# A change to a kernel

A Trainium2 kernel in raw Bass. Each change is traced through the code before it is run; then its result is given, and at the end why.

## The inputs

From the reference program:

~~~python
kernel_name = 'mk_flamingo_gated_d1_seqx_r8_68a506'
~~~

The reference program's inputs, by name, type and shape:

~~~text
x: float32 [8, 128, 256]
ctx_2048: float32 [8, 128, 256]
mask_Bx1x2048_fk1: float32 [8, 1, 256]
g_xattn: float32 [1]
g_ffn: float32 [1]
L0_xattn_Wq: float32 [128, 128]
L0_xattn_bq: float32 [128]
L0_xattn_Wk: float32 [128, 128]
L0_xattn_bk: float32 [128]
L0_xattn_Wv: float32 [128, 128]
L0_xattn_bv: float32 [128]
L0_ffn_W1: float32 [1024, 256]
L0_ffn_W2: float32 [256, 1024]
~~~

## The kernel

This version passes the check below. Parts that the changes do not touch are left out, as marked.

~~~python
from contextlib import ExitStack
import concourse.bass as bass
from concourse import mybir
F32 = mybir.dt.float32
BF16 = mybir.dt.bfloat16
F16 = mybir.dt.float16
ALU = mybir.AluOpType
ACT = mybir.ActivationFunctionType
AX_X = mybir.AxisListType.X
HD = 8
NEG_HI = 999424.0
NEG_LO = 576.0
EPS = 1e-5
ROUND = 1536.0
# ... lines 15 to 21 left out
def gated_block(nc, x, ctx_in, mask, g_xattn, g_ffn, Wq, bq, Wk, bk, Wv, bv, W1, W2, out):
    B, C, T = x.shape
    H = C // HD
    U = H // 2
    FF = W1.shape[0]
    PAIRS = B // 2
    SLOTS = B * U
    AHEAD = 7
    FC = FF // 128
    DC = T // 128
    PROBS = 4
    VEC = 3
    WN = FF * T
    VH = 32
    V_LEN = 2 * DC * H * VH
# ... lines 37 to 40 left out
    PIECES = 4
    with ExitStack() as ctx:
        def sb(name, shape, dt):
            return ctx.enter_context(nc.sbuf_tensor(name, shape, dt))
# ... lines 45 to 49 left out
        ps_max = psum("ps_max", [128, VEC, 512], F32)
        ps_pv = psum("ps_pv", [128, 512], F32)
        x_sb = sb("x_sb", [128, B, T], F32)
        c_sb = sb("c_sb", [128, B, T], F32)
        xn = sb("xn", [128, 2 * T], F32)
        mask_b = sb("mask_b", [128, B, T], F32)
        mask_t = sb("mask_t", [128, B, DC], F32)
        mask_s = sb("mask_s", [128, B, DC], F32)
# ... lines 58 to 62 left out
        bv_b = sb("bv_b", [128, 128], F32)
        gates = sb("gates", [128, 2], F32)
        tg = sb("tg", [128, 2], F32)
# ... lines 66 to 77 left out
        v_aug = sb("v_aug", [128, 2, V_LEN + VH], F32)
# ... lines 79 to 81 left out
        stats = sb("stats", [128, 2, 6], F32)
        mv = sb("mv", [128, 2, 2], F32)
        rstd = sb("rstd", [128, 2], F32)
# ... lines 85 to 87 left out
        nmx = sb("nmx", [128, 2, DC, H], F32)
        nm_rest = sb("nm_rest", [128, DC, U], F32)
        nm3 = sb("nm3", [128, 2, DC, NM], BF16)
        negm = sb("negm", [NM, 2, T], BF16)
        rec = sb("rec", [128, 2 * DC, U], F32)
        attT = sb("attT", [128, T], F32)
        wsum = sb("wsum", [128, 2], F32)
        wmean = sb("wmean", [128, 2], F32)
# ... lines 96 to 105 stand in the diff
        minus_mean2 = sb("minus_mean2", [128, 1], F32)
        y = sb("y", [128, T], F32)
# ... lines 108 to 147 stand in the diff
        def by_entry(table, late):
# ... lines 149 to 181 stand in the diff
        vec_order, vec_ends, exp_order = [], [], []
        for s in range(-AHEAD, LAST):
            if 0 <= s < SLOTS:
                exp_order.append(("exp", s))
            if s + AHEAD < SLOTS:
                vec_order += [("max", 2 * (s + AHEAD)), ("max", 2 * (s + AHEAD) + 1)]
                vec_ends += [("max", 2 * (s + AHEAD)), ("max", 2 * (s + AHEAD) + 1)]
# ... lines 189 to 192 left out
        vec_end = {u: n for n, u in enumerate(vec_ends)}
# ... lines 194 to 196 left out
        exp_bank = [ps_exp[:, n // 2, 512 * (n % 2):512 * (n % 2 + 1)] for n in range(4)]
# ... lines 198 to 212 left out
        def _(sp):
            sp.dma_start(x_sb[:, 0, :], x[0]).then_inc(S["ld_x0"], 16)
            sp.dma_start(wqkv[:, 1, :], Wk).then_inc(S["ld_wk"], 16)
            sp.dma_start(wqkv[:, 0, :], Wq).then_inc(S["ld_wq"], 16)
            def load_mask(b0, b1, done):
                sp.dma_start(mask_b[:, b0:b1, :].rearrange("p b t -> p (b t)"),
                             mask[b0:b1].rearrange("b o t -> o (b t)").to_broadcast([128, (b1 - b0) * T])).then_inc(done, 16)
            flat = mask.rearrange("b o t -> o (b t)")
            sp.dma_start(mrow[:, 0:2 * T], flat[:, 0:2 * T].to_broadcast([AUG, 2 * T])).then_inc(S["ld_mrow0"], 16)
            load_mask(0, 2, S["ld_mask0"])
            sp.dma_start(mflat[:], mask.rearrange("b o (c s) -> (b o c) s", s=128)).then_inc(S["ld_mflat"], 16)
            def aug_to_rows(p, cols, done):
                n = cols.stop - cols.start
                for o in (1, 0):
                    m = aug_m[:, o, p * 2 * T + cols.start:p * 2 * T + cols.stop].unsqueeze(1).to_broadcast([AUG, U, n])
                    sp.dma_start(rows[MASK_ROW::STEP, p % PLACES, :, o, cols], m).then_inc(done, 16)
                    c = aug_s[:, o, cols].unsqueeze(1).to_broadcast([AUG, U, n])
                    sp.dma_start(rows[SHIFT_ROW::STEP, p % PLACES, :, o, cols], c).then_inc(done, 16)
            def part_to_rows(queue, o, p, k, cols, done):
                for g, by in enumerate(SEGMENTS):
                    if by[o] == k:
                        queue.dma_start(rows[g::STEP, p % PLACES, :, o, cols], parts[:, o, k, cols]).then_inc(done, 16)
            first = slice(0, T)
            sp.wait_ge(S["first_hi"], 1)
            part_to_rows(sp, 1, 0, 0, first, S["entry0_rows"])
            sp.wait_ge(S["aug_set0"], 2)
            sp.wait_ge(S["dve_consts"], 2)
            aug_to_rows(0, first, S["entry0_rows"])
            sp.wait_ge(S["first_mid"], 1)
            part_to_rows(sp, 1, 0, 1, first, S["entry0_rows"])
            sp.wait_ge(S["first_low"], 1)
            part_to_rows(sp, 1, 0, 2, first, S["entry0_rows"])
# ... lines 245 to 250 stand in the diff
                k, o = n // 2, 1 - n % 2
                sp.wait_ge(S[("qk_hi", "qk_mid", "qk_low")[k]], 2 * p + 2 - o)
# ... lines 253 to 269 stand in the diff
                sp.dma_start(dst, negm[:, half, :]).then_inc(S["shift_in"], 16)
            for s in range(-AHEAD, LAST):
                for what, b in of_entry(PE_AT, s):
# ... lines 273 to 279 stand in the diff
                        sp.wait_ge(S["aug_set"], 2)
# ... lines 281 to 292 stand in the diff
                        sp.dma_start(out[b], x_sb[:, b, :]).then_inc(S["stored"], 16)
            sp.wait_ge(S["stored"], 16 * B)
        @block.gpsimd
        def _(pool):
            n = [0]
# ... lines 298 to 313 left out
            pool.wait_ge(S["ln_stats"], 1)
            inverse_std(mv[:, 0:1, 1], rstd[:, 0:1], minus_half[:, 0:1]).then_inc(S["rstd_ready"], 1)
            pool.wait_ge(S["ld_mrow0"], 16)
            pool.wait_ge(S["dve_consts"], 1)
            first = slice(0, T)
            second = slice(T, 2 * T)
            rest = slice(2 * T, B * T)
            def mask_rows(cols, done):
                nc.gpsimd.tensor_scalar(aug_m[:, 1, cols], mrow[:, cols], aug_by[:, 0:1], aug_by[:, 1:2],
                                        ALU.mult, ALU.add).then_inc(done, 1)
                nc.gpsimd.tensor_scalar(aug_m[:, 0, cols], mrow[:, cols], aug_by[:, 2:3], 0.0, ALU.mult, ALU.add).then_inc(done, 1)
            mask_rows(first, S["aug_set0"])
            pool.wait_ge(S["ln_stats"], 2)
            link(inverse_std(mv[:, 1:2, 1], rstd[:, 1:2], minus_half[:, 0:1]))
            link(nc.gpsimd.tensor_scalar(minus_mean[:, 1:2], mv[:, 1:2, 0], -1.0, 0.0, ALU.mult, ALU.add))
            nc.gpsimd.tensor_scalar(xn[:, T:2 * T], x_sb[:, 1, :], minus_mean[:, 1:2], rstd[:, 1:2],
                                    ALU.add, ALU.mult).then_inc(S["xn_ready"], 1)
            mask_rows(second, S["aug_set0"])
            def mask_qk(o, p):
# ... lines 333 to 340 stand in the diff
            def qk_rest(o, p):
                cols = pair_cols(p)
                pool.wait_ge(S["qk_hi"], 2 * p + 2 - o)
                nc.gpsimd.tensor_tensor(qk[:, o, cols], qk[:, o, cols], parts[:, o, 0, cols], ALU.subtract).then_inc(S["qk_rest"], 1)
# ... lines 345 to 359 left out
            pool.wait_ge(S["ld_mrow"], 16)
# ... lines 361 to 370 left out
            def pair_normalise(p):
                pool.wait_ge(S["ln_stats"], p + 2)
                if p == 1:
                    pool.wait_ge(S["second_q"], 1)
                    pool.wait_ge(S["first_q"], 1)
                else:
                    pool.wait_ge(S["exp_full"], exp_at[("q", p - 1)] + 1)
                link(inverse_std(mv[:, :, 1], rstd[:], minus_half[:]))
                link(nc.gpsimd.tensor_scalar(minus_mean[:], mv[:, :, 0], -1.0, 0.0, ALU.mult, ALU.add))
                for i in range(2):
                    ins = nc.gpsimd.tensor_scalar(xn[:, i * T:(i + 1) * T], x_sb[:, 2 * p + i, :], minus_mean[:, i:i + 1],
                                                  rstd[:, i:i + 1], ALU.add, ALU.mult)
# ... lines 383 to 389 stand in the diff
                nc.gpsimd.tensor_tensor(v, v, m.to_broadcast([128, 2 * DC, H, HD]), ALU.mult).then_inc(S["v_ready"], 1)
            def normalise_y(b):
                pool.wait_ge(S["ln2_stats"], b + 1)
                link(inverse_std(mv2[:, 1:2], rstd2[:], minus_half[:, 0:1]))
                link(nc.gpsimd.tensor_scalar(minus_mean2[:], mv2[:, 0:1], -1.0, 0.0, ALU.mult, ALU.add))
                nc.gpsimd.tensor_scalar(y[:], x_sb[:, b, :], minus_mean2[:], rstd2[:], ALU.add, ALU.mult).then_inc(S["y_ready"], 1)
            def quant_scale(at, floor, per):
                link(nc.gpsimd.tensor_scalar(at[1], at[0], floor, per, ALU.max, ALU.mult))
                link(nc.gpsimd.tensor_tensor(at[2], at[1], minus_one[:], ALU.pow))
            def quantise_y(b):
                at = [ys[:, b, i:i + 1] for i in range(4)]
                pool.wait_ge(S["y_max"], b + 1)
# ... lines 402 to 404 left out
                nc.gpsimd.tensor_scalar(yq[:], y[:], at[2], ROUND, ALU.mult, ALU.add).then_inc(S["yq_ready"], 1)
                pool.wait_ge(S["w_scaled"], 2)
                nc.gpsimd.tensor_scalar(at[3], at[1], half_mean[:], None, ALU.mult).then_inc(S["y_scale"], 1)
            def quantise_h(b):
                at = [hs[:, b, i:i + 1] for i in range(6)]
                step = ys[:, b, 3:4]
                pool.wait_ge(S["h_max"], 2 * b + 2)
                link(nc.gpsimd.tensor_scalar(at[0], at[0], at[5], step, ALU.max, ALU.mult))
                link(nc.gpsimd.tensor_scalar(at[1], at[0], 1e-5, None, ALU.max))
                link(nc.gpsimd.tensor_tensor(at[2], at[1], minus_one[:], ALU.pow))
# ... lines 415 to 426 stand in the diff
                    if what in ("mask_k", "mask_q"):
                        mask_qk("qk".index(what[-1]), i)
                    if what in ("rest_k", "rest_q"):
                        qk_rest("qk".index(what[-1]), i)
                    if what in ("low_k", "low_q"):
                        qk_low("qk".index(what[-1]), i)
                    if what == "v":
                        mask_v(i)
                    if what == "y" and i not in Y_ON_DVE:
                        normalise_y(i)
                    if what == "rstd":
                        pool.wait_ge(S["ln2_stats"], i + 1)
                        inverse_std(mv2[:, 1:2], rstd2[:], minus_half[:, 0:1]).then_inc(S["rstd2_ready"], 1)
# ... lines 440 to 446 left out
        def _(act):
            act.dma_start(c_sb[:, 0, :], ctx_in[0]).then_inc(ld_c[0], 16)
            for o, bvec in ((0, bq), (1, bk)):
                act.dma_start(bias_r[o:o + 1, :], bvec.rearrange("(o c) -> o c", o=1)).then_inc(S["ld_bias"], 16)
            act.dma_start(x_sb[:, 1, :], x[1]).then_inc(S["ld_x1"], 16)
            act.dma_start(c_sb[:, 1, :], ctx_in[1]).then_inc(ld_c[1], 16)
            act.dma_start(wqkv[:, 2, :], Wv).then_inc(S["ld_wv"], 16)
            for o, g in ((0, g_xattn), (1, g_ffn)):
                act.dma_start(gates[:, o:o + 1], g.rearrange("(o c) -> o c", o=1).to_broadcast([128, 1])).then_inc(S["ld_gates"], 16)
            act.dma_start(bv_b[:], bv.rearrange("(o c) -> o c", o=1).to_broadcast([128, 128])).then_inc(S["ld_bv"], 16)
            def first_part(o, k):
                act.wait_ge(S["first_rest" if k else "first_qk"], 2 - o)
                nc.scalar.activation(parts[:, o, k, 0:T], qk[:, o, 0:T], ACT.Copy).then_inc(S["first_mid" if k else "first_hi"], 1)
# ... lines 460 to 468 left out
            def add_bias(o, p):
                cols = pair_cols(p)
                if p == 0:
                    act.wait_ge(S["bias_ready"], 1)
                    act.wait_ge(S["second_q" if o == 0 else "second_k"], 1)
                    src = second_bank["qk"[o]]
                else:
# ... lines 476 to 478 left out
                    if p == 1:
                        act.wait_ge(S["first_low"], 2)
                    src = ps_exp[:, n % 2, 0:2 * T]
                nc.scalar.activation(qk[:, o, cols], src, ACT.Identity, bias=bias[:, o:o + 1]).then_inc(S["qk_evac"], 1)
# ... lines 483 to 500 left out
            act.wait_ge(S["ld_gates"], 32)
            nc.scalar.activation(tg[:], gates[:], ACT.Tanh).then_inc(S["tg_ready"], 1)
            def sum_weights(w):
                act.wait_ge(S["ld_w2"] if w else S["ld_w1"], 16 * PIECES)
                nc.scalar.activation(w_q[w][:], w_nat[w][:], ACT.Abs, accum_out=wsum[:, w:w + 1]).then_inc(S["w_sum"], 1)
            def round_weights(w):
                act.wait_ge(S["w_scaled"], 2)
                act.wait_ge(S["w_sum"], w + 1)
                nc.scalar.activation(w_q[w][:], w_nat[w][:], ACT.Copy, bias=ROUND,
                                     scale=wscale[:, w:w + 1]).then_inc(S["w_rounded"], 1)
            def copy_weights(w):
                n = exp_at[(("w_turn1", "w_turn2")[w], 0)]
                act.wait_ge(S["exp_full"], n + 1)
                for half in range(2):
                    src = ps_exp[:, n % 2, 512 * half:512 * (half + 1)].bitcast(F16)
                    if w == 0:
                        dst = w1T[:, :, :].rearrange("d k (c p) -> d c k p", c=FC)[:, 4 * half:4 * half + 4]
                        src = src.rearrange("d (c k p) -> d c k p", c=4, k=DC)
                    else:
# ... lines 520 to 525 stand in the diff
                elif b >= 1:
                    act.wait_ge(S["shift_in"], 16 * (2 * b - 2 + half))
                nc.scalar.activation(negm[:, half, :], ps_pv[0:NM, SHIFT_COL:SHIFT_COL + T // 2].bitcast(BF16),
                                     ACT.Copy).then_inc(S["shift_out"], 1)
                if b == 0 and half == 0:
                    act.wait_ge(S["shift_out"], 1)
                    act.dma_start(rows[SHIFT_ROW::2 * STEP, 0, 0:UQ, 0, 0:T], negm[:, 0, :]).then_inc(S["shift0_in"], 16)
            for s in range(-AHEAD, LAST):
# ... lines 534 to 542 left out
                if s % 4 == 1:
# ... lines 544 to 547 left out
                    for what, i in of_entry(PE_AT, s):
                        if what in ("shift0", "shift1"):
                            copy_shift(i, int(what[-1]))
                if s % 4 == 1 and 5 <= s < SLOTS + 2:
                    q = (s - 3) // 2
                    act.wait_ge(S["pv_done"], q + 1)
# ... lines 554 to 559 stand in the diff
                    if what in ("w_round1", "w_round2"):
                        round_weights(int(what[-1]) - 1)
                    if what in ("w_turn1", "w_turn2"):
                        copy_weights(int(what[-1]) - 1)
                    if what in ("k", "q"):
                        add_bias("qk".index(what), i)
                    if what in ("hi_k", "hi_q"):
                        cast_hi("qk".index(what[-1]), i)
                    if what in ("mid_k", "mid_q"):
                        cast_mid("qk".index(what[-1]), i)
                    if what == "y_turn":
                        act.wait_ge(S["y_turned"], i + 1)
                        if i >= 1:
                            act.wait_ge(S["vec_full"], vec_at[("up1", i - 1)] + 1)
                        nc.scalar.activation(yT[:], ps_pv[:, Y_COL:Y_COL + T // 2].bitcast(F16), ACT.Copy,
                                             bias=-ROUND).then_inc(S["y_out"], 1)
                    if what in ("up0", "up1"):
# ... lines 577 to 585 stand in the diff
                        if i >= 1:
                            act.wait_ge(S["vec_full"], vec_at[("down", i - 1)] + 1)
                        if i in H_ON_DVE:
                            act.wait_ge(S["h_half"], 1)
                            nc.scalar.activation(hT[:, 0:512], ps_exp[:, n % 2, 0:256].bitcast(F16), ACT.Copy,
                                                 bias=-ROUND).then_inc(S["h_half_out"], 1)
                            act.wait_ge(S["exp_full"], n + 1)
                            nc.scalar.activation(hT[:, 512:1024], ps_exp[:, n % 2, 512:768].bitcast(F16), ACT.Copy,
                                                 bias=-ROUND).then_inc(S["mix_out"], 1)
                        else:
                            act.wait_ge(S["exp_full"], n + 1)
                            nc.scalar.activation(hT[:], ps_exp[:, n % 2, 0:512].bitcast(F16), ACT.Copy,
                                                 bias=-ROUND).then_inc(S["mix_out"], 1)
        @block.vector
        def _(dve):
# ... lines 601 to 617 left out
            nc.vector.tensor_scalar(aug_by[:, 1:2], aug_by[:, 0:1], -1.0, None, ALU.mult).then_inc(S["dve_consts"], 1)
            link(nc.vector.memset(aug_s[:], 0.0))
            nc.vector.tensor_scalar(aug_s[:, 1, :], aug_s[:, 1, :], aug_by[:, 5:6], None, ALU.add).then_inc(S["dve_consts"], 1)
            dve.wait_ge(S["ld_x0"], 16)
            entry_stats(0, 0).then_inc(S["ln_stats"], 1)
            dve.wait_ge(S["ld_bias"], 32)
            nc.vector.tensor_copy(bias_p[:].rearrange("r (i d u) -> r i d u", i=2, u=U),
                                  bias_r[:].rearrange("r (u i d) -> r i d u", u=U, i=2)).then_inc(S["bias_row"], 1)
            def turn_projection(o):
                dve.wait_ge(S["turned_w"], (1, 0, 3)[o] + 1)
                src = turn_bank["qkv"[o]][:, 0:128]
                if o < 2:
                    src = src.rearrange("c (u i d) -> c i d u", u=U, i=2)
                    dst = wT[:, o, :].rearrange("c (i d u) -> c i d u", i=2, u=U)
                    nc.vector.tensor_scalar(dst, src, HD ** -0.5 if o == 0 else 1.0, None, ALU.mult).then_inc(S["w_turned"], 1)
                else:
                    nc.vector.tensor_copy(wT[:, 2, :], src).then_inc(S["w_turned"], 1)
            turn_projection(1)
            turn_projection(0)
            dve.wait_ge(S["rstd_ready"], 1)
            nc.vector.tensor_scalar(xn[:, 0:T], x_sb[:, 0, :], mv[:, 0, 0:1], rstd[:, 0:1],
                                    ALU.subtract, ALU.mult).then_inc(S["xn_ready"], 1)
            dve.wait_ge(S["turned_w"], 3)
            nc.vector.tensor_copy(bias[:, 1:2], turn_bank["bias"][:, 1:2])
            nc.vector.tensor_scalar(bias[:, 0:1], turn_bank["bias"][:, 0:1], HD ** -0.5, None, ALU.mult).then_inc(S["bias_ready"], 1)
            dve.wait_ge(S["bias_ready"], 1)
            dve.wait_ge(S["ld_mask0"], 16)
            def first_masked(o):
                dve.wait_ge(S["first_k" if o else "first_q"], 1)
                nc.vector.scalar_tensor_tensor(out=qk[:, o, 0:T], in0=first_bank["qk"[o]], scalar=bias[:, o:o + 1],
                                               in1=mask_b[:, 0, :], op0=ALU.add, op1=ALU.mult).then_inc(S["first_qk"], 1)
            def first_rest(o):
                dve.wait_ge(S["first_hi"], 2 - o)
                nc.vector.tensor_tensor(qk[:, o, 0:T], qk[:, o, 0:T], parts[:, o, 0, 0:T], ALU.subtract).then_inc(S["first_rest"], 1)
            def first_low(o):
                dve.wait_ge(S["first_mid"], 2 - o)
                nc.vector.tensor_tensor(parts[:, o, 2, 0:T], qk[:, o, 0:T], parts[:, o, 1, 0:T], ALU.subtract).then_inc(S["first_low"], 1)
# ... lines 655 to 657 left out
            dve.wait_ge(S["ld_x1"], 16)
# ... lines 659 to 661 left out
            nc.vector.bn_aggr(mv[:, 1, :], stats[:, 1, :]).then_inc(S["ln_stats"], 1)
            first_low(0)
            turn_projection(2)
            dve.wait_ge(S["mask_turned"], 1)
            nc.vector.tensor_copy(mask_t[:].rearrange("s b c -> s (b c)"), turn_bank["mask"][:, 0:B * DC]).then_inc(S["positions"], 1)
            for i in range(2):
                link(nc.vector.memset(v_aug[:, i], 0.0))
                ins = nc.vector.memset(v_aug[:, i, 16:16 + V_LEN].rearrange("s (n d) -> s n d", d=VH)[:, :, HD:HD + 1], 1.0)
                ins.then_inc(S["v_clear"], 1)
            def pair_stats(p):
                dve.wait_ge(S["ld_x2"] if p == 1 else S["ld_x_rest"], 16)
                dve.wait_ge(S["xn_ready"], p + 1)
# ... lines 674 to 695 stand in the diff
                dve.wait_ge(S["vec_full"], at + 1)
                nc.vector.tensor_reduce(nmx[:, b % 2, :, u // UQ * U + hh * UQ + u % UQ],
                                        ps_max[:, at % VEC, :].rearrange("t (c s) -> t c s", c=DC), AX_X,
                                        ALU.max, negate=True).then_inc(S["vec_out"], 1)
            def split_shift(b, half):
                dve.wait_ge(S["vec_out"], vec_end[("max", 2 * (U * b + UQ * (half + 1)) - 1)] + 1)
                dve.wait_ge(S["nm_clear"], 1)
                if b >= 1:
                    dve.wait_ge(S["shift_turned"], 2 * b - 1 + half)
                src = nmx[:, b % 2, :, U * half:U * (half + 1)].rearrange("t c (i u) -> t c i u", i=2)
                to = [nm3[:, half].rearrange("t c (i k u) -> t k c i u", i=2, k=SHIFTS)[:, k] for k in range(PARTS)]
# ... lines 707 to 711 left out
            def weight_scales():
                at = vec_at[("w_total", 0)]
                dve.wait_ge(S["vec_full"], at + 1)
                dve.wait_ge(S["tg_ready"], 1)
                nc.vector.tensor_scalar(wmean[:], ps_max[:, at % VEC, 0:2], 1.0 / float(WN), 1e-5, ALU.mult, ALU.max).then_inc(S["vec_out"], 1)
                dve.wait_ge(S["vec_out"], vec_end[("w_total", 0)] + 1)
# ... lines 718 to 720 left out
            def attention_out(b):
# ... lines 722 to 727 left out
                nc.vector.tensor_tensor(attT[:].rearrange("t (i h d) -> t i h d", i=2 * DC, h=U),
                                        o_ps[:, :, 0:U * HD].rearrange("t i (h d) -> t i h d", h=U),
                                        rec[:].unsqueeze(3).to_broadcast([128, 2 * DC, U, HD]),
                                        ALU.mult).then_inc(S["vec_out"], 1)
            def add_attention(b):
                at, end = vec_at[("back", b)], vec_end[("back", b)]
                dve.wait_ge(S["vec_full"], at + 1)
                nc.vector.tensor_tensor(x_sb[:, b, :], x_sb[:, b, :], ps_max[:, at % VEC, 0:T], ALU.add).then_inc(S["vec_out"], 1)
                dve.wait_ge(S["vec_out"], end + 1)
                if b >= 1:
                    dve.wait_ge(S["y_ready"], b)
                link(nc.vector.bn_stats(stats2[:], x_sb[:, b, :]))
                nc.vector.bn_aggr(mv2[:], stats2[:]).then_inc(S["ln2_stats"], 1)
            def y_max(b):
                dve.wait_ge(S["y_ready"], b + 1)
                nc.vector.tensor_reduce(ys[:, b, 0:1], y[:], AX_X, ALU.max, apply_absolute_value=True).then_inc(S["y_max"], 1)
            def normalise_y(b):
                dve.wait_ge(S["rstd2_ready"], Y_ON_DVE.index(b) + 1)
                nc.vector.tensor_scalar(y[:], x_sb[:, b, :], mv2[:, 0:1], rstd2[:], ALU.subtract, ALU.mult).then_inc(S["y_ready"], 1)
            def quantise_y(b):
                at = [ys[:, b, i:i + 1] for i in range(4)]
                dve.wait_ge(S["y_max"], b + 1)
# ... lines 750 to 752 left out
                nc.vector.tensor_scalar(yq[:], y[:], at[2], ROUND, ALU.mult, ALU.add).then_inc(S["yq_ready"], 1)
                nc.vector.tensor_scalar(at[3], at[1], half_mean[:], None, ALU.mult).then_inc(S["y_scale"], 1)
            def quantise_h(b):
                at = [hs[:, b, i:i + 1] for i in range(6)]
                step = ys[:, b, 3:4]
                dve.wait_ge(S["h_max"], 2 * b + 2)
                dve.wait_ge(S["y_scale"], b + 1)
                link(nc.vector.tensor_scalar(at[0], at[0], at[5], step, ALU.max, ALU.mult))
                link(nc.vector.tensor_scalar(at[1], at[0], 1e-5, None, ALU.max))
                link(nc.vector.reciprocal(at[2], at[1]))
                link(nc.vector.tensor_scalar(at[3], at[2], step, 127.0, ALU.mult, ALU.mult))
# ... lines 764 to 783 stand in the diff
            for s in range(-AHEAD, LAST):
# ... lines 785 to 790 stand in the diff
                    if what == "w_total":
                        weight_scales()
                    if what == "stats":
                        pair_stats(i)
                    if what == "v":
                        add_bias_v(i)
                    if what == "att":
                        attention_out(i)
                    if what == "back":
# ... lines 800 to 815 left out
        def _(pe):
# ... lines 817 to 819 left out
            def project_one(what, b, bank):
                if what == "k":
                    pe.wait_ge(ld_c[b], 16)
                    return nc.tensor.matmul(bank, wT[:, 1, :], c_sb[:, b, :], start=True, stop=True)
                pe.wait_ge(S["xn_ready"], b + 1)
# ... lines 825 to 828 left out
            pe.wait_ge(S["w_turned"], 1)
            project_one("k", 0, first_bank["k"]).then_inc(S["first_k"], 1)
            pe.wait_ge(S["bias_row"], 1)
            nc.tensor.transpose(turn_bank["bias"][:, 0:2], bias_p[:], ident[0:2, 0:2]).then_inc(S["turned_w"], 1)
            pe.wait_ge(S["w_turned"], 2)
            project_one("q", 0, first_bank["q"]).then_inc(S["first_q"], 1)
            turn_projection("v", "ld_wv")
            pe.wait_ge(S["ld_mflat"], 16)
            nc.tensor.transpose(turn_bank["mask"][:, 0:B * DC], mflat[:], ident[0:16, 0:16]).then_inc(S["mask_turned"], 1)
            project_one("k", 1, second_bank["k"]).then_inc(S["second_k"], 1)
            pe.wait_ge(S["w_turned"], 3)
            pe.wait_ge(S["positions"], 1)
            project_one("q", 1, second_bank["q"]).then_inc(S["second_q"], 1)
            def project(what, p, bank):
                if what != "q":
                    pe.wait_ge(ld_c[2 * p], 16)
                    pe.wait_ge(ld_c[2 * p + 1], 16)
                both = c_sb[:, 2 * p:2 * p + 2, :].rearrange("c b t -> c (b t)")
                if what == "q":
                    pe.wait_ge(S["xn_ready"], p + 2)
                    return nc.tensor.matmul(bank, wT[:, 0, :], xn[:], start=True, stop=True)
                if what == "k":
                    return nc.tensor.matmul(bank, wT[:, 1, :], both, start=True, stop=True)
                for j in range(2 * DC):
# ... lines 853 to 858 stand in the diff
                    pe.wait_ge(S["vec_out"], vec_end[vec_order[n - VEC]] + 1)
                elif n < 2:
                    pe.wait_ge(S["first_qk"], 2)
                elif n == 2:
                    pe.wait_ge(S["qk_evac"], 1)
# ... lines 864 to 870 stand in the diff
                    elif what in ("k", "q"):
                        pe.wait_ge(S["qk_evac"], 2 * i + 2 - "qk".index(what))
                    elif what in ("w_turn1", "w_turn2"):
                        pe.wait_ge(S["w_copied"], (2, 4)[what == "w_turn2"])
# ... lines 875 to 882 left out
            def turn_weights(w):
# ... lines 884 to 886 left out
                for j in range(16):
                    c, a = j // 2, j % 2
                    src = w_q[0][:, c * T + a * 128:c * T + (a + 1) * 128] if w == 0 else \
# ... lines 890 to 912 left out
            def attend(q, c):
                b, half = q // 4, q % 2
# ... lines 915 to 988 left out
            def down(b):
# ... lines 990 to 1061 left out
~~~

## The check

Each version is built for the chip and then run in the instruction-level simulator with its race detector on. The run must end, and the outputs must be finite and agree with the reference within bounds. A version can fail by a data race, a semaphore race, a deadlock, NaN or inf, wrong values, a read of memory that it has not written, or a refusal by the build. The simulator fills memory that was never written with NaN and refuses most reads of bytes that still belong to an earlier tile.

## Change 1, to the kernel above

~~~diff
--- before.py
+++ after.py
@@ -96,10 +96,14 @@
         wscale = sb("wscale", [128, 2], F32)
         half_mean = sb("half_mean", [128, 1], F32)
         gate_mean = sb("gate_mean", [128, 1], F32)
+        hb = sb("hb", [128, FF], F32)
         w1T = sb("w1T", [128, DC, FF], BF16)
         w2T = sb("w2T", [128, FC, T], BF16)
         w_nat = [sb(f"w{w + 1}_nat", [128, WN // 128], F32) for w in range(2)]
         w_q = [sb(f"w{w + 1}_q", [128, WN // 128], F16) for w in range(2)]
+        hb_last = w_nat[0][:, 0:FF]
+        def hb_of(b):
+            return hb_last if b == B - 1 else hb[:]
         stats2 = sb("stats2", [128, 6], F32)
         mv2 = sb("mv2", [128, 2], F32)
         rstd2 = sb("rstd2", [128, 1], F32)
@@ -108,40 +112,39 @@
         yq = sb("yq", [128, T], F16)
         yT = sb("yT", [128, T], BF16)
         ys = sb("ys", [128, B, 4], F32)
-        hb = sb("hb", [128, FF], F32)
         hs = sb("hs", [128, B, 6], F32)
         hq = sb("hq", [128, FF], F16)
         hT = sb("hT", [128, FF], BF16)
-        names = """ld_x0 ld_x1 ld_x2 ld_x_rest ld_mask0 ld_mask_rest ld_mrow0 ld_mrow ld_mflat ld_wq ld_wk ld_wv ld_bias ld_bv ld_gates ld_w1 ld_w2
+        names = """ld_x0 ld_x1 ld_x2 ld_x_rest ld_mask0 ld_mask1 ld_mask_rest ld_mrow0 ld_mrow ld_mflat ld_wq ld_wk ld_wv ld_bias ld_bv ld_gates ld_w1 ld_w2
             eye eye16 consts dve_consts nm_clear aug_set0 aug_set tg_ready
             turned_w w_turned bias_row bias_ready mask_turned mask_ready positions
-            ln_stats rstd_ready xn_ready first_k first_q first_qk first_hi first_rest first_mid first_low
+            ln_stats rstd_ready xn_ready first_k first_q first_qk first_hi first_rest first_mid first_low first_v v_bias
             entry0_rows shift_turned shift_out y_turned y_out
             second_k second_q qk_evac qk_masked qk_hi qk_rest qk_mid qk_low
             v_ready v_clear
             vec_full vec_out mix_out exp_full exp_done tanh_done
             nm_ready shift0_in shift_in pv_done pv_copied
-            ln2_stats y_ready y_max y_scale yq_ready h_max h_scale hq_ready h_half h_half_out rstd2_ready stored
+            ln2_stats y_ready y_max y_scale yq_ready h_max h_scale hq_ready h_half h_half_out rstd2_ready h_last_scale stored
             w_sum w_tot w_scaled w_rounded w_quant w_copied silu_done dve pool""".split()
         S = {n: sem(n) for n in names}
         ld_c = [sem(f"ctx_in{b}") for b in range(B)]
         ld_c = ld_c[0:3] + [ld_c[2]] + [ld_c[4]] * (B - 4)
         qk_rows = [sem(f"qk_rows_in{p}") for p in range(PAIRS)]
         aug_rows = [sem(f"aug_rows_in{p}") for p in range(PAIRS)]
-        PE_ENTRY = {"shift0": -3, "shift1": 1, "att": 10, "back": 12, "y_turn": 17, "up0": 19, "up1": 21,
-                    "h_turn": 27, "down": 30}
-        DVE_ENTRY = {"nm0": 3 - AHEAD, "nm1": 7 - AHEAD, "att": 10, "back": 12, "y_max": 14, "silu0": 19, "silu1": 21,
-                     "h_max0": 22, "h_max1": 23, "down": 30}
-        POOL_ENTRY = {"y": 12, "y_quant": 14, "h_quant": 23}
-        PE_LATE = {B - 3: {"up1": 20, "h_turn": 23, "down": 24},
-                   B - 2: {"back": 11, "y_turn": 13, "up0": 14, "up1": 15, "h_turn": 18, "down": 20},
-                   B - 1: {"back": 11, "y_turn": 13, "up0": 14, "up1": 14, "h_turn": 16, "down": 17}}
-        DVE_LATE = {B - 3: {"silu1": 20, "h_max0": 20, "h_max1": 21, "down": 24},
-                    B - 2: {"back": 11, "y": 11, "y_max": 11, "y_quant": 11, "silu0": 14, "silu1": 15, "h_max0": 15, "h_max1": 16,
-                            "down": 20},
-                    B - 1: {"back": 11, "y": 11, "y_max": 11, "y_quant": 11, "silu0": 14, "silu1": 14, "h_max0": 15, "h_max1": 15,
-                            "h_quant": 15, "down": 17}}
-        POOL_LATE = {B - 3: {"h_quant": 21}, B - 2: {"rstd": 11, "h_quant": 16}, B - 1: {"rstd": 11}}
+        PE_ENTRY = {"shift0": -3, "shift1": 1, "att": 10, "back": 12, "y_turn": 17, "up0": 21, "up1": 23, "h_turn": 30, "down": 35}
+        DVE_ENTRY = {"nm0": 3 - AHEAD, "nm1": 7 - AHEAD, "att": 10, "back": 12, "y_max": 14, "silu0": 22, "silu1": 24,
+                     "h_max0": 23, "h_max1": 25, "down": 35}
+        POOL_ENTRY = {"y": 12, "y_quant": 14, "h_quant": 25}
+        PE_LATE = {B - 4: {"h_turn": 27, "down": 28},
+                   B - 3: {"up1": 22, "h_turn": 24, "down": 25},
+                   B - 2: {"up0": 19, "up1": 19, "h_turn": 23, "down": 24},
+                   B - 1: {"back": 11, "y_turn": 13, "up0": 14, "up1": 14, "h_turn": 17, "down": 18}}
+        DVE_LATE = {B - 4: {"down": 28},
+                    B - 3: {"silu0": 21, "silu1": 22, "h_max0": 22, "h_max1": 22, "down": 25},
+                    B - 2: {"y": 12, "y_max": 12, "y_quant": 12, "silu0": 20, "silu1": 21, "h_max0": 21, "h_max1": 21, "down": 24},
+                    B - 1: {"back": 11, "y": 12, "y_max": 12, "y_quant": 12, "silu0": 14, "silu1": 14, "h_max0": 15, "h_max1": 15,
+                            "h_quant": 15, "down": 18}}
+        POOL_LATE = {B - 3: {"h_quant": 22}, B - 2: {"rstd": 12, "h_quant": 21}, B - 1: {"rstd": 11}}
         Y_ON_DVE, H_ON_DVE = (B - 2, B - 1), (B - 1,)
         STEPS = ("shift0", "shift1", "nm0", "nm1", "att", "back", "rstd", "y", "y_max", "y_quant", "y_turn", "up0", "up1", "silu0", "silu1",
                  "h_max0", "h_max1", "h_quant", "h_turn", "down")
@@ -149,33 +152,38 @@
             steps = [{**table, **late.get(b, {})} for b in range(B)]
             return [{w: at[w] for w in STEPS if w in at} for at in steps]
         PE_AT, DVE_AT, POOL_AT = by_entry(PE_ENTRY, PE_LATE), by_entry(DVE_ENTRY, DVE_LATE), by_entry(POOL_ENTRY, POOL_LATE)
-        PE_PAIR = {"k": -10, "q": -9}
-        DVE_PAIR = {"stats": -12}
-        ACT_PAIR = {"k": -10, "q": -9, "hi_k": -9, "hi_q": -8, "mid_k": -8, "mid_q": -7}
-        POOL_PAIR = {"xn": -12, "mask_k": -10, "mask_q": -9, "rest_k": -9, "rest_q": -8, "low_k": -8, "low_q": -7}
-        ROWS_AT = -8
+        PE_PAIR = {"k": -14, "q": -13}
+        DVE_PAIR = {"stats": -16}
+        ACT_PAIR = {"k": -14, "q": -13, "hi_k": -12, "hi_q": -11, "mid_k": -10, "mid_q": -9}
+        POOL_PAIR = {"xn": -15, "mask_k": -14, "mask_q": -13, "rest_k": -12, "rest_q": -11, "low_k": -10, "low_q": -9}
+        PE_FIRST = {"k": -12, "q": -8}
+        DVE_FIRST = {"stats": -12}
+        ACT_FIRST = {"k": -12, "q": -8, "hi_k": -9, "hi_q": -7, "mid_k": -8, "mid_q": -6}
+        POOL_FIRST = {"mask_k": -12, "xn": -11, "mask_q": -8, "rest_k": -9, "rest_q": -7, "low_k": -8, "low_q": -6}
+        ROWS_FIRST, ROWS_AT = -7, -10
         V_AT = -7
+        MASK_V_AT = -2
         X_REST_AT, WEIGHTS_AT = 1, 3
         W_AT = {"w_sum1": 8, "w_sum2": 12, "w_total": 13, "w_round1": 14, "w_round2": 15, "w_clip1": 15, "w_clip2": 16,
                 "w_turn1": 17, "w_turn2": 20}
         W_DVE = {"w_total": 13}
-        LAST = U * (B - 1) + 18
+        LAST = U * (B - 1) + 19
         def of_entry(table, s):
             return [(w, b) for b in range(B) for w, at in table[b].items() if s == U * b + at]
-        def of_pair(table, s):
-            return [(w, p) for p in range(1, PAIRS) for w, at in table.items() if s == max(2 * U * p - AHEAD + at, 1 - AHEAD)]
+        def of_pair(table, first, s):
+            return [(w, p) for p in range(1, PAIRS) for w, at in (first if p == 1 else table).items() if s == 2 * U * p - AHEAD + at]
         def of_weights(s, table=W_AT):
             return [(w, 0) for w, at in table.items() if s == at]
         def of_v(s):
-            return [("v", p) for p in range(PAIRS) if s == (2 * U * p + V_AT if p else -1)]
+            return [("v", p) for p in range(1, PAIRS) if s == 2 * U * p + V_AT]
         def pe_events(s):
-            return of_weights(s) + of_pair(PE_PAIR, s) + of_v(s) + of_entry(PE_AT, s)
+            return of_weights(s) + of_pair(PE_PAIR, PE_FIRST, s) + of_v(s) + of_entry(PE_AT, s)
         def dve_events(s):
-            return of_entry(DVE_AT, s) + of_weights(s, W_DVE) + of_v(s) + of_pair(DVE_PAIR, s)
+            return of_entry(DVE_AT, s) + of_weights(s, W_DVE) + of_v(s) + of_pair(DVE_PAIR, DVE_FIRST, s)
         def act_events(s):
-            return of_weights(s) + of_entry(PE_AT, s) + of_pair(ACT_PAIR, s)
+            return of_weights(s) + of_entry(PE_AT, s) + of_pair(ACT_PAIR, ACT_FIRST, s)
         def pool_events(s):
-            return of_weights(s) + of_entry(POOL_AT, s) + of_v(s) + of_pair(POOL_PAIR, s)
+            return of_weights(s) + of_entry(POOL_AT, s) + of_v(s) + of_pair(POOL_PAIR, POOL_FIRST, s)
         MIX = ("h_turn",)
         ON_VEC = ("w_total", "v", "att", "back", "up0", "up1", "down")
         VEC_END = {"w_total": "w_total", "v": "v", "att": "att", "back": "back", "silu0": "up0", "silu1": "up1", "down": "down"}
@@ -245,6 +253,7 @@
             sp.dma_start(mrow[:, 2 * T:B * T], flat[:, 2 * T:B * T].to_broadcast([AUG, (B - 2) * T])).then_inc(S["ld_mrow"], 16)
             sp.dma_start(x_sb[:, 2:4, :], x[2:4].rearrange("b c t -> c b t")).then_inc(S["ld_x2"], 16)
             sp.dma_start(c_sb[:, 2:4, :], ctx_in[2:4].rearrange("b c t -> c b t")).then_inc(ld_c[2], 16)
+            load_mask(2, 4, S["ld_mask1"])
             sp.wait_ge(S["aug_set0"], 4)
             aug_to_rows(0, slice(T, 2 * T), aug_rows[0])
             def pair_part(p, n):
@@ -253,17 +262,7 @@
                 part_to_rows(sp, o, p, k, pair_cols(p), qk_rows[p])
             for n in range(2 * PARTS):
                 pair_part(0, n)
-            load_mask(2, B, S["ld_mask_rest"])
-            def load_weights(n):
-                w, i = n // PIECES, n % PIECES
-                c0, c1 = FC // PIECES * i, FC // PIECES * (i + 1)
-                if w == 0:
-                    sp.dma_start(w_nat[0].rearrange("p (c d) -> p c d", c=FC)[:, c0:c1],
-                                 W1.rearrange("(c p) d -> p c d", p=128)[:, c0:c1]).then_inc(S["ld_w1"], 16)
-                else:
-                    f0, f1 = FF // PIECES * i, FF // PIECES * (i + 1)
-                    sp.dma_start(w_nat[1].rearrange("p (a f) -> p a f", a=DC)[:, :, f0:f1],
-                                 W2.rearrange("(a p) f -> p a f", p=128)[:, :, f0:f1]).then_inc(S["ld_w2"], 16)
+            load_mask(4, B, S["ld_mask_rest"])
             def send_shift(b, half):
                 sp.wait_ge(S["shift_out"], 2 * b + half + 1)
                 dst = rows[SHIFT_ROW::2 * STEP, b // 2 % PLACES, UQ * half:UQ * (half + 1), 0, (b % 2) * T:(b % 2 + 1) * T]
@@ -273,7 +272,7 @@
                     if what in ("shift0", "shift1") and (what, b) != ("shift0", 0):
                         send_shift(b, int(what[-1]))
                 for p in range(1, PAIRS):
-                    at = s - (2 * U * p - AHEAD + ROWS_AT)
+                    at = s - (2 * U * p - AHEAD + (ROWS_FIRST if p == 1 else ROWS_AT))
                     if at == -4:
                         if p >= PLACES:
                             sp.wait_ge(S["exp_full"], exp_at[("exp", 2 * U * (p - PLACES + 1) - 1)] + 1)
@@ -281,12 +280,6 @@
                         aug_to_rows(p, slice(0, 2 * T), aug_rows[p])
                     if 0 <= at < 2 * PARTS:
                         pair_part(p, at)
-                if 0 <= s - WEIGHTS_AT < 2 * PIECES:
-                    load_weights(s - WEIGHTS_AT)
-                if s == X_REST_AT:
-                    sp.dma_start(x_sb[:, 4:B, :], x[4:B].rearrange("b c t -> c b t")).then_inc(S["ld_x_rest"], 16)
-                if s == X_REST_AT + 1:
-                    sp.dma_start(c_sb[:, 4:B, :], ctx_in[4:B].rearrange("b c t -> c b t")).then_inc(ld_c[4], 16)
                 for what, b in of_entry(DVE_AT, s):
                     if what == "down":
                         sp.wait_ge(S["vec_out"], vec_end[("down", b)] + 1)
@@ -333,8 +326,8 @@
                 m = 2 * p + 1 - o
                 cols = pair_cols(p)
                 pool.wait_ge(S["qk_evac"], m + 1)
-                if p == 1:
-                    pool.wait_ge(S["ld_mask_rest"], 16)
+                if p:
+                    pool.wait_ge(S["ld_mask1" if p == 1 else "ld_mask_rest"], 16)
                 nc.gpsimd.tensor_tensor(qk[:, o, cols], qk[:, o, cols],
                                         mask_b[:, 2 * p + cols.start // T:2 * p + 2, :].rearrange("p b t -> p (b t)"),
                                         ALU.mult).then_inc(S["qk_masked"], 1)
@@ -383,7 +376,10 @@
                 ins.then_inc(S["xn_ready"], 1)
             def mask_v(p):
                 pool.wait_ge(S["mask_ready"], 1)
-                pool.wait_ge(S["vec_out"], vec_end[("v", p)] + 1)
+                if p:
+                    pool.wait_ge(S["vec_out"], vec_end[("v", p)] + 1)
+                else:
+                    pool.wait_ge(S["v_bias"], 1)
                 v = v_aug[:, p % 2, 16:16 + V_LEN].rearrange("s (i n) -> s i n", i=2 * DC)
                 v = v.rearrange("s i (h d) -> s i h d", h=H)[:, :, :, 0:HD]
                 m = mask_s[:, 2 * p:2 * p + 2, :].rearrange("s b c -> s (b c)").unsqueeze(2).unsqueeze(3)
@@ -415,12 +411,14 @@
                 link(nc.gpsimd.tensor_scalar(at[3], at[2], step, 127.0, ALU.mult, ALU.mult))
                 if b >= 1:
                     pool.wait_ge(S["exp_full"], exp_at[("h_turn", b - 1)] + 1)
-                nc.gpsimd.tensor_scalar(hq[:], hb[:], at[3], ROUND, ALU.mult, ALU.add).then_inc(S["hq_ready"], 1)
+                nc.gpsimd.tensor_scalar(hq[:], hb_of(b), at[3], ROUND, ALU.mult, ALU.add).then_inc(S["hq_ready"], 1)
                 nc.gpsimd.tensor_scalar(at[4], at[1], gate_mean[:], None, ALU.mult).then_inc(S["h_scale"], 1)
             def clip_weights(w):
                 pool.wait_ge(S["w_rounded"], w + 1)
                 nc.gpsimd.tensor_scalar(w_q[w][:], w_q[w][:], ROUND + 1.0, ROUND - 1.0, ALU.min, ALU.max).then_inc(S["w_quant"], 1)
             for s in range(-AHEAD, LAST):
+                if s == MASK_V_AT:
+                    mask_v(0)
                 for what, i in pool_events(s):
                     if what == "xn":
                         pair_normalise(i)
@@ -520,6 +518,16 @@
                         dst = w2T[:, 4 * half:4 * half + 4, :]
                         src = src.rearrange("f (c d) -> f c d", c=4)
                     nc.scalar.activation(dst, src, ACT.Copy, bias=-ROUND).then_inc(S["w_copied"], 1)
+            def load_weights(n):
+                w, i = n // PIECES, n % PIECES
+                c0, c1 = FC // PIECES * i, FC // PIECES * (i + 1)
+                if w == 0:
+                    act.dma_start(w_nat[0].rearrange("p (c d) -> p c d", c=FC)[:, c0:c1],
+                                 W1.rearrange("(c p) d -> p c d", p=128)[:, c0:c1]).then_inc(S["ld_w1"], 16)
+                else:
+                    f0, f1 = FF // PIECES * i, FF // PIECES * (i + 1)
+                    act.dma_start(w_nat[1].rearrange("p (a f) -> p a f", a=DC)[:, :, f0:f1],
+                                 W2.rearrange("(a p) f -> p a f", p=128)[:, :, f0:f1]).then_inc(S["ld_w2"], 16)
             def copy_shift(b, half):
                 if b == 1 and half == 0:
                     act.wait_ge(S["shift0_in"], 16)
@@ -554,6 +562,12 @@
                     if q // 4:
                         act.wait_ge(S["vec_full"], vec_at[("att", q // 4 - 1)] + 1)
                     nc.scalar.activation(pv_sb[:, q // 2 % 2, :], ps_pv[:, 0:T], ACT.Copy).then_inc(S["pv_copied"], 1)
+                if 0 <= s - WEIGHTS_AT < 2 * PIECES:
+                    load_weights(s - WEIGHTS_AT)
+                if s == X_REST_AT:
+                    act.dma_start(x_sb[:, 4:B, :], x[4:B].rearrange("b c t -> c b t")).then_inc(S["ld_x_rest"], 16)
+                if s == X_REST_AT + 1:
+                    act.dma_start(c_sb[:, 4:B, :], ctx_in[4:B].rearrange("b c t -> c b t")).then_inc(ld_c[4], 16)
                 for what, i in act_events(s):
                     if what in ("w_sum1", "w_sum2"):
                         sum_weights(int(what[-1]) - 1)
@@ -577,9 +591,9 @@
                         n, o = vec_at[(what, i)], 512 * int(what[-1])
                         act.wait_ge(S["vec_full"], n + 1)
                         act.wait_ge(S["y_scale"], i + 1)
-                        if i >= 1:
+                        if 1 <= i < B - 1:
                             act.wait_ge(S["hq_ready"], i)
-                        nc.scalar.activation(hb[:, o:o + 512], ps_max[:, n % VEC, :], ACT.Tanh,
+                        nc.scalar.activation(hb_of(i)[:, o:o + 512], ps_max[:, n % VEC, :], ACT.Tanh,
                                              scale=ys[:, i, 3:4]).then_inc(S["tanh_done"], 1)
                     if what == "h_turn":
                         n = exp_at[(what, i)]
@@ -674,22 +688,27 @@
                 for i in range(2):
                     ins = entry_stats(i, 2 * p + i)
                 ins.then_inc(S["ln_stats"], 1)
+            def set_bias_v(p, src):
+                out_v = v_aug[:, p % 2, 16:16 + V_LEN].rearrange("s (i h d) -> s i h d", i=2 * DC, h=H)[:, :, :, 0:HD]
+                in_v = src.rearrange("s (i h d) -> s i h d", i=2 * DC, h=H)
+                by = bv_b[:].rearrange("s (i h d) -> s i h d", i=1, h=H).to_broadcast([128, 2 * DC, H, HD])
+                return nc.vector.tensor_tensor(out_v, in_v, by, ALU.add)
             def add_bias_v(p):
                 at = vec_at[("v", p)]
-                if p == 0:
-                    dve.wait_ge(S["tg_ready"], 1)
-                    dve.wait_ge(S["positions"], 1)
-                    nc.vector.tensor_scalar(mask_s[:], mask_t[:], tg[:, 0:1], None, ALU.mult).then_inc(S["mask_ready"], 1)
-                    dve.wait_ge(S["ld_bv"], 16)
-                if p < 2:
-                    dve.wait_ge(S["v_clear"], p + 1)
+                if p == 1:
+                    dve.wait_ge(S["v_clear"], 2)
                 else:
                     dve.wait_ge(S["pv_done"], U * (p - 1))
                 dve.wait_ge(S["vec_full"], at + 1)
-                out_v = v_aug[:, p % 2, 16:16 + V_LEN].rearrange("s (i h d) -> s i h d", i=2 * DC, h=H)[:, :, :, 0:HD]
-                in_v = ps_max[:, at % VEC, :].rearrange("s (i h d) -> s i h d", i=2 * DC, h=H)
-                by = bv_b[:].rearrange("s (i h d) -> s i h d", i=1, h=H).to_broadcast([128, 2 * DC, H, HD])
-                nc.vector.tensor_tensor(out_v, in_v, by, ALU.add).then_inc(S["vec_out"], 1)
+                set_bias_v(p, ps_max[:, at % VEC, :]).then_inc(S["vec_out"], 1)
+            dve.wait_ge(S["v_clear"], 1)
+            dve.wait_ge(S["first_v"], 1)
+            dve.wait_ge(S["ld_bv"], 16)
+            set_bias_v(0, exp_bank[0]).then_inc(S["v_bias"], 1)
+            def mask_by_gate():
+                dve.wait_ge(S["tg_ready"], 1)
+                dve.wait_ge(S["positions"], 1)
+                nc.vector.tensor_scalar(mask_s[:], mask_t[:], tg[:, 0:1], None, ALU.mult).then_inc(S["mask_ready"], 1)
             def row_max(g, hh):
                 b, u = g // U, g % U
                 at = vec_at[("max", 2 * g + hh)]
@@ -764,20 +783,23 @@
                 dve.wait_ge(S["exp_full"], exp_at[("h_turn", b - 1)] + 1)
                 for half in range(2):
                     o = slice(512 * half, 512 * (half + 1))
-                    nc.vector.tensor_scalar(hq[:, o], hb[:, o], at[3], ROUND, ALU.mult, ALU.add).then_inc(S["hq_ready"], 1)
-                nc.vector.tensor_scalar(at[4], at[1], gate_mean[:], None, ALU.mult).then_inc(S["h_scale"], 1)
+                    nc.vector.tensor_scalar(hq[:, o], hb_of(b)[:, o], at[3], ROUND, ALU.mult, ALU.add).then_inc(S["hq_ready"], 1)
+                nc.vector.tensor_scalar(at[4], at[1], gate_mean[:], None, ALU.mult).then_inc(S["h_last_scale"], 1)
             def silu(b, half):
                 at, o = vec_at[(f"up{half}", b)], 512 * half
                 dve.wait_ge(S["tanh_done"], 2 * b + half + 1)
-                nc.vector.scalar_tensor_tensor(out=hb[:, o:o + 512], in0=hb[:, o:o + 512], scalar=1.0, in1=ps_max[:, at % VEC, :],
+                nc.vector.scalar_tensor_tensor(out=hb_of(b)[:, o:o + 512], in0=hb_of(b)[:, o:o + 512], scalar=1.0, in1=ps_max[:, at % VEC, :],
                                                op0=ALU.add, op1=ALU.mult).then_inc(S["vec_out"], 1)
             def h_max(b, half):
                 dve.wait_ge(S["vec_out"], vec_end[(f"up{half}", b)] + 1)
-                nc.vector.tensor_reduce(hs[:, b, 5 * half:5 * half + 1], hb[:, 512 * half:512 * (half + 1)], AX_X, ALU.max,
+                nc.vector.tensor_reduce(hs[:, b, 5 * half:5 * half + 1], hb_of(b)[:, 512 * half:512 * (half + 1)], AX_X, ALU.max,
                                         apply_absolute_value=True).then_inc(S["h_max"], 1)
             def add_ffn(b):
                 at = vec_at[("down", b)]
-                dve.wait_ge(S["h_scale"], b + 1)
+                if b in H_ON_DVE:
+                    dve.wait_ge(S["h_last_scale"], 1)
+                else:
+                    dve.wait_ge(S["h_scale"], b + 1)
                 dve.wait_ge(S["vec_full"], at + 1)
                 nc.vector.scalar_tensor_tensor(out=x_sb[:, b, :], in0=ps_max[:, at % VEC, 0:T], scalar=hs[:, b, 4:5],
                                                in1=x_sb[:, b, :], op0=ALU.mult, op1=ALU.add).then_inc(S["vec_out"], 1)
@@ -785,6 +807,8 @@
                 if s + AHEAD < SLOTS:
                     row_max(s + AHEAD, 0)
                     row_max(s + AHEAD, 1)
+                if s == MASK_V_AT:
+                    mask_by_gate()
                 for what, i in dve_events(s):
                     if what in ("nm0", "nm1"):
                         split_shift(i, int(what[-1]))
@@ -853,6 +877,8 @@
                     ins = nc.tensor.matmul(bank[:, j * 128:(j + 1) * 128], both[:, j * 128:(j + 1) * 128],
                                            wT[:, 2, :], start=True, stop=True)
                 return ins
+            pe.wait_ge(S["w_turned"], 3)
+            project("v", 0, exp_bank[0]).then_inc(S["first_v"], 1)
             def take_vec(u):
                 n = vec_at[u]
                 if n >= VEC:
@@ -864,7 +890,9 @@
                 return ps_max[:, n % VEC, :]
             def take_exp(u):
                 n = exp_at[u]
-                if n >= 2:
+                if n < 2:
+                    pe.wait_ge(S["v_bias"], 1)
+                else:
                     what, i = exp_order[n - 2]
                     if what == "exp":
                         pe.wait_ge(S["exp_done"], i + 1)
~~~

### Trace

1. The hunks in order.
 - `hb` moves up, and `hb_last = w_nat[0][:, 0:FF]` is added, with `hb_of(b)` choosing it for entry B-1.
 - New semaphores: `ld_mask1`, `first_v`, `v_bias`, `h_last_scale`.
 - Schedules: later `up`/`h_turn`/`down` slots, separate `*_FIRST` pair tables, `of_v` from p=1, `LAST` +1.
 - SP: mask split into 2:4 and 4:B. Weight loads and the rest of x and c move to the ACT queue.
 - Pool: `mask_qk` waits per pair; `mask_v(0)` is called at s=-2 and waits on `v_bias`; `hb_of` in `quantise_h`.
 - DVE: `set_bias_v(0, exp_bank[0])` in the prologue; `mask_by_gate` at s=-2; `h_last_scale` in `add_ffn`.
 - PE: `project("v", 0, exp_bank[0])` in the prologue; `take_exp` with n<2 waits on `v_bias`.

2. Sizes. `mflat` is turned with `ident[0:16, 0:16]` into `B * DC` columns, so B*DC=16. The copy `hT[:, 512:1024]` gives FF=1024 and FC=8. `ps_exp[:, n % 2, 0:2*T]` and two 128-chunks per 256 columns give T=256, DC=2, B=8, PAIRS=4. C=128, so H=16, U=8 and SLOTS=64. `LAST` = 56+19 = 75. `w_nat[0]` is [128, 2048] F32, so `hb_last` covers columns 0..1023 and fits. Total SBUF does not grow.

3. Does anything still read `w_nat[0]` when entry 7 writes `hb_last`? Readers are `sum_weights(0)` and `round_weights(0)`, both on ACT, at s=8 and s=14. The first write is the ACT Tanh for `up0` of entry 7, at s=56+14=70. Ordering these accesses on ACT needs a wait or an explicit drain, and here a semaphore chain gives it: the Tanh waits `vec_full` for `up0`, whose matmuls need w1T, copied from turned weights, which needed `w_quant` from Pool after `w_rounded`. That chain covers the reads.

4. Tanh for i=7 drops the `hq_ready` wait, since `hb_last` is separate from `hb`. For i=1..6 the wait remains `hq_ready >= i`. Pool increments once for each of entries 0..6, and DVE twice for entry 7. Could DVE's increments for entry 7 meet a wait meant for Pool's entries? Entry 6's Tanh waits for 6, met by Pool entries 0..5. DVE's entry 7 waits `exp_full` for `h_turn` of entry 6, which follows Pool's `hq` of entry 6, so all seven Pool increments precede it. That count stays clean.

5. `h_scale` is the second. Formerly DVE's own entry 7 increment shared it with Pool. Pool issues `hq_ready` before `at[4]` with `h_scale`, so entry 7's DVE increment could overtake Pool's seventh. `add_ffn(7)` now waits `h_last_scale >= 1`, written only by entry 7. `add_ffn(6)` waits `h_scale >= 7`, from Pool alone. The split removes an ambiguity.

6. Schedule order on DVE for the tail. Entry 6: base 48; silu0 at 68, silu1 at 69, h_max both at 69, down at 72. Entry 7: base 56; back 67, y 68, y_max 68, y_quant 68, silu 70, 70, h_max 71, 71, h_quant 71, down 74 (= LAST-1, included). PE: entry 6 up0/up1 at 67, h_turn 71, down 72; entry 7 back 67, y_turn 69, up0/up1 70, h_turn 73, down 74. Pool entry 6 h_quant 69; it waits `h_max >= 14`, which DVE reaches at 69.

7. Is there a cycle at entry 7's h_quant on DVE at s=71? It waits `exp_full` of `h_turn` entry 6, issued by PE at 71. PE reaches it after up0/up1 of entry 7 at 70, whose `take_vec` waits for banks three units back. Order on `ps_max` near the end is: up0(6), up1(6), back(7) at 67 (`of_entry` iterates b ascending), then up0(7), up1(7), down(6), down(7). up0(7) needs up0(6) ended (silu0 at 68); up1(7) needs up1(6) (69); down(6) needs back(7) (67); down(7) needs up0(7) (70). DVE at 71 thus waits only on PE work at 71, whose `hq_ready` for entry 6 is Pool's at s=69. Pool's `hq` for entry 6 waits `h_turn` of entry 5: 40+24=64. No cycle.

8. The `y` buffers: DVE's y(6) is at 48+12=60, with back(6) at 60 ahead of it; `STEPS` order puts back, y, y_max, y_quant. Pool's rstd(6) at s=60 waits `ln2_stats >= 7`. Entry 7 back at 67 waits `y_ready >= 7`, met at 60. y(7) overwrites `y` after y_quant(6), and between them DVE waits on `vec_out` for back(7), its own increment issued after y_quant(6). The y_turn for 6 is at 48+17=65 and for 7 at 69, so `yq` is overwritten at 68, after PE's read at 65; the guarding wait lies in lines 750 to 752, left out. up0(6) at 67 follows ACT's copy at 65. y_turn(7) at 69 comes after up1(6) at 67, and ACT's `yT` copy waits `vec_full` of up1(6).

9. First trips of the pairs. For p=1 the base is 16-7=9. PE k at -3, q at 1; ACT k -3, hi_k 0, mid_k 1, q 1, hi_q 2, mid_q 3; Pool mask_k -3, xn -2, rest_k 0, low_k 1, mask_q 1, rest_q 2, low_q 3. DVE stats at -3. Rows begin at s=2; the aug step `at == -4` is s=-2. exp 16 needs the rows: max for slot 16 is at s=9, and rows end at s=7. For p=2: base 25, stats 9, xn 10, k 11, q 12, hi_k 13, hi_q 14, mid 15, 16, rows 15..20. For p=3: base 41, rows 31..36; the aug at 27 waits `exp_full` if PLACES is 2 for exp 31, which PE issues at s=31. SP then blocks at s=27 until PE's slot 31, and PE at s=31 needs max matmuls up to slot 38, fed by pair 2 rows sent by 20. SP's shift sends due at 27..31 matter: entry 4 shift0 is at 32-3=29, entry 3 shift1 at 25. exp 31 belongs to entry 3, whose shifts were sent at s=25 or before. So no cycle appears with two places.

10. DVE stats(1) at s=-3 waits `ld_x2` and `xn_ready >= 2`: DVE's own, and Pool's prologue. Pool xn at s=-2 waits `ln_stats >= 3`, so Pool reaches it after mask_k(1) at -3, which waits `qk_evac >= 3`. ACT's k(1) at -3 needs PE k(1) at -3, which uses `take_exp`.

11. `exp_bank[0]` is `ps_exp[:, 0, 0:512]`. Who else used this bank in the prologue? The names `turn_bank`, `first_bank`, `second_bank` and their banks are left out (198 to 212). `take_exp` for n<2 previously waited on nothing printed, so the bank lay outside the prologue's banks or was held by earlier waits; the new PE wait `w_turned >= 3` comes after DVE's `turn_projection(2)`, which follows first_low(0) and the reads of bias, first k and q. The one later reader is `turn_bank["mask"]`, copied by DVE after; PE has already waited `positions >= 1` before second_q, so that read is done. Second_k and second_q are read by ACT and by nothing PE waited on here; `take_vec` guards n==2 with `qk_evac >= 1`, which places second_k's bank among `ps_max`, and `n<2` with `first_qk`. Bank 0 is consistent with being free.

12. The `v` write and read: matmuls wait `ld_c[0]`, `ld_c[1]` and `w_turned >= 3`; DVE waits `v_clear >= 1` for the memsets, `first_v` and `ld_bv`, then increments `v_bias`. Does `v_clear >= 1` cover slot 0? The first memset pair increments it after `link`, so yes. Next, `take_exp` with n<2 includes both units 0 and 1; later n chain through the earlier ones. k(1) in exp order lies at -3, so it is n=0, and waits `v_bias`. In ACT, `n % 2` bank with `first_low` for p==1 remains. No cycle: DVE's prologue does not depend on the loop.

13. `mask_by_gate` at s=-2 on DVE waits `tg_ready`, from ACT's prologue, and `positions`. Before it, stats(1) at -3 and row_max for slots 4 and below run. Pool's `mask_v(0)` at s=-2 waits `mask_ready` and `v_bias`, then increments `v_ready` first; pairs 1.. follow at 9, 25, 41, so counts stay 1..4. PE's exp 0 attends later and uses `v_ready`.

14. The `ld_mask1` and `ld_mask_rest` loads: pair 1 needs entries 2:4, pair 2 and later 4:8. `if p:` for p=0 columns uses entry 1 under `ld_mask0`, which DVE waited; Pool's order comes from `qk_evac` >= 1, which comes after `bias_ready`, but `ld_mask0` itself is waited on by DVE after `bias_ready`. Pool's own p=0 wait would stand in no new line; the hunk leaves the p=0 path unchanged, and `ld_mask0` could reach Pool in left-out lines 345 to 359.

15. ACT DMAs: `load_weights` at s=3..10, `sum_weights(0)` at 8 waits `ld_w1 >= 64`, issued at 3..6; `w_sum2` at 12 waits for issues up to s=10. x[4:] at s=1 and c[4:] at s=2, before stats(2) at 9. `x_sb[:,4:]` was unread before. All issue ahead of the waits on the same queue, so ACT cannot block itself.

16. ACT order against DVE at the tail: ACT's up0(6) Tanh at 67 waits `hq_ready >= 6`, from Pool h_quant(5) at 40+22=62. Entry 4: base 32, h_quant 57, h_turn 59, down 60; entry 5 up0 at 61, up1 62, silu 61 and 62, h_max 62, Pool 62. Entry 3 (table): up0 45, up1 47, silu0 46, silu1 48, h_max0 47, h_max1 49, h_quant 49, h_turn 54, down 59; entry 4 up0 at 53, after h_quant(3) at 49. silu lags up by a slot, so three VEC banks hold: up0 at 45, then max 2 per slot. max pairs at s=46 wait for up0's silu0 at 46 only after DVE's row_max of that slot; PE's second max at 46 needs the unit three back, up0(45), ended by DVE silu0 at 46, which DVE reaches after row_max(s=46) both halves. The question is whether this cycles: `take_vec(u)` waits `vec_end[vec_order[n-3]]`. At PE s=46 the order after up0 is max a, max b (s=46), then at 47 max c. If maxes are issued before events in each slot, up0 at n, a=n+1, b=n+2, c=n+3. c waits for up0's end, at DVE s=46 after row_max a, b. DVE needs nothing from c. Closed with no slack left. With silu1 at 48 and up1 at 47 the same holds.

17. Any slot where another unit follows up0 in its own slot would break this while max units still follow. Entry events also in slot 45: base 24, up0(3)=24+21=45; entry 4 has shift1 33, att 42, back 44; v at 16p-7: 41. up1(3)=47: none. Entry 2 up0 at 37, up1 at 39; entry 1 at 29, 31; entry 0 at 21, 23; down(0) at 35, down(1) at 43, down(2) at 51. None shares a slot with 21, 23, 29, 31, 37, 39, 45, 47; entry 4 up0 53, up1 55 has down none, and 55 has max up to s=56. w_total is at 13. Closed.

18. Forecast: the riskiest new access is `exp_bank[0]` shared by the early value projection, closed by `v_bias` in `take_exp`; the unseen bank map is the residue. The version is expected to pass.

Verdict before the run: it passes the check (chance of passing: 75 in 100).

### Result

The version passed the check. It also gave the right result on a Trainium2 chip.

## Why change 1 passed

A near version failed with a semaphore race:

~~~text
SemaphoreRace: DVE (I-1863) waits for semaphore $177 h_scale >= 7, which can be met by Pool (I-570) (incremented it to 7) and also by DVE (I-1861) (incremented it to 8): on hardware the wait may pass after either.
~~~

From that version to this one (the hunks that bear on the fault; one other is left out):

~~~diff
--- before.py
+++ after.py
@@ -125,5 +125,5 @@
             vec_full vec_out mix_out exp_full exp_done tanh_done
             nm_ready shift0_in shift_in pv_done pv_copied
-            ln2_stats y_ready y_max y_scale yq_ready h_max h_scale hq_ready h_half h_half_out rstd2_ready stored
+            ln2_stats y_ready y_max y_scale yq_ready h_max h_scale hq_ready h_half h_half_out rstd2_ready h_last_scale stored
             w_sum w_tot w_scaled w_rounded w_quant w_copied silu_done dve pool""".split()
         S = {n: sem(n) for n in names}
@@ -785,5 +785,5 @@
                     o = slice(512 * half, 512 * (half + 1))
                     nc.vector.tensor_scalar(hq[:, o], hb_of(b)[:, o], at[3], ROUND, ALU.mult, ALU.add).then_inc(S["hq_ready"], 1)
-                nc.vector.tensor_scalar(at[4], at[1], gate_mean[:], None, ALU.mult).then_inc(S["h_scale"], 1)
+                nc.vector.tensor_scalar(at[4], at[1], gate_mean[:], None, ALU.mult).then_inc(S["h_last_scale"], 1)
             def silu(b, half):
                 at, o = vec_at[(f"up{half}", b)], 512 * half
@@ -797,5 +797,8 @@
             def add_ffn(b):
                 at = vec_at[("down", b)]
-                dve.wait_ge(S["h_scale"], b + 1)
+                if b in H_ON_DVE:
+                    dve.wait_ge(S["h_last_scale"], 1)
+                else:
+                    dve.wait_ge(S["h_scale"], b + 1)
                 dve.wait_ge(S["vec_full"], at + 1)
                 nc.vector.scalar_tensor_tensor(out=x_sb[:, b, :], in0=ps_max[:, at % VEC, 0:T], scalar=hs[:, b, 4:5],
~~~

The place where the near version broke was `h_scale`. `quantise_h` for entries 0 to 6 runs on Pool and raises it to 7; entry 7 runs on DVE (`H_ON_DVE`). The new tables put entry 7's `h_quant` at slot 56+15=71, ahead of entry 6's `down` at 48+24=72 on the same DVE queue. DVE's entry 7 path waits `exp_full` of entry 6's `h_turn`. Pool's entry 6 raises `hq_ready` before the `at[4]` instruction that raises `h_scale`, and no printed wait orders that increment before DVE's.

The near version raised `h_scale` on DVE too. Its message says the `h_scale >= 7` wait can be met by Pool (I-570), to 7, and also by DVE (I-1861), to 8. `b + 1` = 7 makes the waiter `add_ffn(6)`; I-1861 is entry 7's `at[4]`, the only DVE instruction in the printed code that raised `h_scale`. If DVE's came first, the wait could pass before Pool wrote `hs[:, 6, 4:5]`. The rule, from the message: a wait must not be open to an uncounted increment that can also meet it and is ordered neither after the wait nor after the increments it counts.

`S["h_last_scale"]`, raised once and waited on only by `add_ffn(7)`, closes it. The kernel before the change shared `h_scale` safely: `down` for entry 6 stood at 48+20=68, before `h_quant` at 71, so the wait preceded DVE's increment. The chip result belongs to this version; the near version on a chip is not run.

The trace in hindsight. The forecast was right. Step 5 decided it, with step 6's slots 71 and 72, although step 18 named `exp_bank[0]` the riskiest access.

Step 5 is false in "Formerly DVE's own entry 7 increment ... could overtake Pool's seventh": before the change, `add_ffn(6)` at 68 waited for 7 ahead of the DVE increment at 71.

Step 16 is false in "PE's second max at 46 needs the unit three back, up0(45)": with up0 as unit n, that max is n+2 and needs n-1; n+3, the first max of 47, needs up0, as the step says later.

Step 13 stops one slot short in "row_max for slots 4 and below run": at s=-2 the loop issues `row_max(s + AHEAD, ...)` for slot 5 before `mask_by_gate()`, so slots 0 to 5 precede it. The conclusion does not change.

Steps 3, 8 and 11 rested on left-out lines: the weight-turning waits, `yq`'s guard and the bank map. The pass settles those for this version.

To carry over. When a reschedule moves a second engine's increment of a shared semaphore ahead of a wait for the first engine's count, check that the increment is ordered after the first engine's counted increments, or that it has its own semaphore.
